# A change to a kernel

A Trainium2 kernel in raw Bass. Each change is traced through the code before it is run; then its result is given, and at the end why.

## The inputs

From the reference program:

~~~python
kernel_name = 'mk_gnn_preln_d2_gnn_r64_59b6d0'
~~~

The reference program's inputs, by name, type and shape:

~~~text
x: float32 [100000, 64]
src: int32 [50000]
dst: int32 [50000]
edge_attr_32: float32 [50000, 32]
L0_gnn_u: float32 [16, 1]
L0_gnn_W1: float32 [97, 128]
L0_gnn_b1: float32 [128]
L0_gnn_W2: float32 [128, 64]
L0_gnn_b2: float32 [64]
L1_gnn_W: float32 [64, 64]
L1_gnn_b: float32 [64]
~~~

## The kernel

This version passes the check below. Parts that the changes do not touch are left out, as marked.

~~~python
from contextlib import ExitStack
import concourse.bass as bass
from concourse import mybir
F32 = mybir.dt.float32
I32 = mybir.dt.int32
U32 = mybir.dt.uint32
BF16 = mybir.dt.bfloat16
F16 = mybir.dt.float16
ALU = mybir.AluOpType
ACT = mybir.ActivationFunctionType
AX = mybir.AxisListType
P = 128
N = 100000
E = 50000
FE = 32
D = 64
HID = 128
EPS = 1e-5
COLS = 512
POS = P * COLS
BT = 4
BLK = BT * P
BLOCKS = -(-E // BLK)
PAIRS = BLOCKS // 2
STEP = 1024
UNIT = 128
PER = 8
WP = 112
CONST = (126, 127)
AHEAD = 2
REC = 66
KEY = 64
GROUPS = 800
SPAN = 12
LAST = BLOCKS * PER
PAD = GROUPS * UNIT
DUMMY = STEP
ROWS = BLOCKS * STEP + DUMMY
HALF_E = E // 2
# ... lines 40 to 45 left out
HRING = 2
RRING = 4
WRING = 4
# ... lines 49 to 54 left out
assert HRING * STEP <= SPAN * GROUPS // 2
def valid(n):
    return 0 <= n < BLOCKS
def build(nc, x, src, dst, edge_attr, u, W1, b1, W2, b2, W, b, out):
# ... lines 59 to 61 left out
    recs = [nc.dram_tensor(f"records{s}", [(BLOCKS + 1) * BLK, REC], F32).ap() for s in range(2)]
    with ExitStack() as ctx:
# ... lines 64 to 67 left out
        def sem(name):
            return ctx.enter_context(nc.semaphore(name))
        def several(name, k):
            return [sem(f"{name}_{b_}") for b_ in range(k)]
        def two(name):
            return several(name, 2)
        ident = sb("ident", [P, P])
        one = sb("one", [P, P])
        one_b = sb("one_b", [P, P], BF16)
        pos_i = sb("pos_i", [P, COLS], I32)
        pos_f = sb("pos_f", [P, COLS])
        next_pos = sb("next_pos", [P, COLS])
        low_i = sb("low_i", [P, COLS], I32)
        dummy_f = sb("dummy_f", [P, COLS])
        prow_i = sb("prow_i", [P, P], I32)
        flip = sb("flip", [P, 7, P])
        psign_i = sb("psign_i", [P, 1], I32)
        psign = sb("psign", [P, 1])
        eps_t = sb("eps_t", [P, 1])
# ... lines 87 to 93 stand in the diff
        limit_i = sb("limit_i", [1, GROUPS], I32)
        limit = sb("limit", [1, GROUPS])
        pad_rec = sb("pad_rec", [P, DUMMY // P * D])
        w1_s = sb("w1_s", [96, HID])
        w1u = sb("w1u", [P, 1])
        b1_s = sb("b1_s", [P, 1])
        u_s = sb("u_s", [P, 1])
        w2_s = sb("w2_s", [P, D])
        b2_bc = sb("b2_bc", [P, D])
        w_s = sb("w_s", [D, 2 * D])
        b_bc = sb("b_bc", [P, D])
        wb_s = sb("wb_s", [D + 1, D])
        wd = sb("wd", [P, 2, D])
        bias_z = sb("bias_z", [P, 1])
        r0 = sb("r0", [P, P])
        c_neg = sb("c_neg", [P, D])
        added_rows = sb("added_rows", [P, D])
# ... lines 111 to 134 left out
        dn_f = sb("dn_f", [P, COLS])
        ds_f = sb("ds_f", [P, COLS])
# ... lines 137 to 143 left out
        bound = sb("bound", [P, SPAN])
        bound_u = sb("bound_u", [P, SPAN])
        signs = sb("signs", [P, SPAN])
        less = sb("less", [P, SPAN + 1])
        in_group = sb("in_group", [P, SPAN], F16)
        shared = sb("shared", [P, SPAN * GROUPS], F16)
        above = shared[:, :].rearrange("p (k g) -> p k g", g=GROUPS)
        shared_f = shared[:, :].bitcast(F32)
        sign_out = sb("sign_out", [P, COLS])
        over = sb("over", [1, GROUPS])
        over2 = sb("over2", [1, GROUPS])
        start_row = [sb(f"start_row{s}", [1, GROUPS], I32) for s in range(2)]
        start_f = sb("start_f", [1, GROUPS])
        wrong = sb("wrong", [P, 6])
# ... lines 158 to 162 left out
        c_rows = [sb(f"c_rows{b_}", [96, 2 * BLK]) for b_ in range(2)]
        feats = [sb(f"feats{b_}", [96, BLK]) for b_ in range(2)]
        carry = sb("carry", [96, 1])
        hid = [sb(f"hid{b_}", [P, BLK]) for b_ in range(2)]
        dn_i, ds_i = hid[0][:, :].bitcast(I32), hid[1][:, :].bitcast(I32)
        rec = [sb(f"rec{b_}", [P, BT, REC]) for b_ in range(RRING)]
        win = [sb(f"win{b_}", [P, 8, REC]) for b_ in range(WRING)]
        rel = [sb(f"rel{b_}", [P, PER]) for b_ in range(2)]
        hot0 = [sb(f"oneh{b_}", [P, PER // 2, 3, UNIT]) for b_ in range(HRING)]
        hot1 = [shared_f[:, STEP * b_:STEP * (b_ + 1)].rearrange("p (s n) -> p s n", n=UNIT) for b_ in range(HRING)]
        din = [sb(f"din{b_}", [P, 2, BLK]) for b_ in range(2)]
        dout = [sb(f"dout{b_}", [P, 2, BLK]) for b_ in range(ORING)]
# ... lines 175 to 182 left out
        gagg = sb("gagg", [D + 1, BLK])
        p_g = [ps(f"p_g{b_}", [P, BLK]) for b_ in range(2)]
        p_z = [ps(f"p_z{b_}", [P, BLK]) for b_ in range(2)]
        p_m = [ps(f"p_m{b_}", [P, BLK]) for b_ in range(2)]
        p_t = ps("p_t", [P, COLS])
        p_u = ps("p_u", [P, COLS])
        p_e = [[p_t, p_u], [p_t, p_u, p_z[1]]]
        p_d = [[p_m[0]], [p_m[0], p_z[0]]]
        p_s = [(p_t, p_u), p_m]
        nodes = p_m[1][:, 0:2 * UNIT]
        s_w = sem("weights_loaded")
        s_const = sem("constants_made")
        s_pool = sem("pool_step")
        s_v = sem("vector_step")
        s_src = sem("src_loaded")
        s_pad = sem("pads_set")
        s_dpad = sem("dst_pads_set")
        s_dstl = sem("dst_loaded")
        s_dplane = sem("dst_planes")
        s_dturn = sem("dst_turned")
        s_dcols = sem("dst_columns")
        s_bound = sem("bounds_made")
# ... lines 205 to 211 stand in the diff
        s_fast = sem("choice_made")
        table_ok = sem("table_ok")
        s_tail = sem("tail_filled")
        s_tt = two("to_turn")
        s_pt = two("pe_turned")
        s_pw = sem("pe_weights")
        s_flip = sem("flips_counted")
        s_keys = sem("keys_made")
        s_gi = sem("gather_indices_ready")
        s_col = sem("sorted_columns_copied")
        s_row = sem("rows_ready")
        s_rw = sem("rows_written")
        s_wts = sem("weights_ready")
        pool_blocks = sem("pool_blocks")
        pe_blocks = sem("pe_blocks")
        sp_steps = sem("sp_steps")
        s_r0 = sem("r0_ready")
        s_preset = sem("windows_preset")
# ... lines 230 to 263 left out
        def win_count(k):
            return sum(16 * PER // (2 if j < BLOCKS else 1) for j in range(k % WRING, k + 1, WRING))
# ... lines 266 to 282 left out
        def rec_rows(side, n):
            return recs[side][BLK * n:BLK * (n + 1), :].rearrange("(p t) r -> p (t r)", t=BT)
        @block.sync
        def _(sp):
# ... lines 287 to 304 left out
            sp.wait_ge(s_dpad, 1)
            full = E // COLS
            for t, a in ((dn_i, dst), (ds_i, src)):
                sp.dma_start(t[0:full, :], as_rows(a[0:full * COLS])).then_inc(s_dstl, 16)
                sp.dma_start(t[full:full + 1, 0:E - full * COLS], as_row(a[full * COLS:E])).then_inc(s_dstl, 16)
            sp.dma_start(pair[0:full - 1, :], as_rows(dst[COLS - 1:COLS - 1 + (full - 1) * COLS])[:, 0:2]).then_inc(s_dstl, 16)
            sp.dma_start(pair[full - 1:full, :], as_row(dst[full * COLS - 1:full * COLS + 1])).then_inc(s_dstl, 16)
            sp.wait_ge(s_const, 1)
            for s in range(2):
                sp.dma_start(recs[s][BLOCKS * BLK:, :].rearrange("(p t) r -> p (t r)", t=BT), pad_rec[:, 0:BT * REC]).then_inc(s_tail, 16)
# ... lines 315 to 323 left out
            def windows(side, m):
                g = BLOCKS * side + m
                starts = start_row[side][0:1, PER * m:PER * (m + 1) if side == 0 else PER * m + PER // 2]
                _, at = nc.values_load_multi_w_load_instructions(starts, engines=[mybir.EngineType.SP], min_val=0, max_val=E,
                                                                 skip_runtime_bounds_check_because="each start is a count of rows, lowered to its limit on the chip")
                for n in range(AHEAD + 1) if m == 0 else [min(m + AHEAD, BLOCKS - 1)]:
# ... lines 330 to 333 left out
                for q in range(PER // 2):
                    if side == 0:
                        sp.dma_start(win[g % WRING][0:WP, 2 * q:2 * q + 2, :],
                                     recs[side][bass.ds(at[2 * q], 2 * WP), :].rearrange("(a p) r -> p a r", a=2)).then_inc(win_in[g % WRING], 16)
                    else:
                        sp.dma_start(win[g % WRING][0:WP, q, :], recs[side][bass.ds(at[q], WP), :]).then_inc(win_in[g % WRING], 16)
# ... lines 340 to 350 left out
            for k in range(2):
                for r in range(3):
                    sp.dma_start(c_rows[k][FE * r:FE * (r + 1), :],
                                 rows_src[r, 2 * BLK * k:2 * BLK * (k + 1)].partition_broadcast(FE)).then_inc(rows_in[k], 16)
            for n in range(BLOCKS + SRC_PUT + 2):
                if n == SRC_WIN:
                    sp.wait_ge(s_preset, WRING)
# ... lines 358 to 367 left out
            sp.sem_inc(table_ok, 1)
# ... lines 369 to 379 left out
            with sp.Else():
                def dense(side, table, to):
                    def step(n):
# ... lines 383 to 391 left out
                        sp.sem_inc(sp_steps, 1)
# ... lines 393 to 395 left out
                def load_records(side):
                    with nc.sync.Fori(0, BLOCKS) as n:
                        sp.dma_start(rec[0][:, :, 0:D], recs[side][bass.ds(BLK * n, BLK), 0:D].rearrange("(p t) d -> p t d", t=BT)).then_inc(g_row_in[side], 16)
                        sp.wait_ge(g_sent[side], 16 * BT * (n + 1))
                        sp.sem_inc(sp_steps, 1)
# ... lines 401 to 415 left out
                with nc.sync.Fori(0, BLOCKS) as n:
                    sp.dma_start(c_rows[0][0:D, 0:BLK], rows_dst[0, bass.ds(BLK * n, BLK)].partition_broadcast(D)).then_inc(g_c, 16)
                    sp.wait_ge(g_rec, n + 1)
                    sp.dma_start(recs[1][bass.ds(BLK * n, BLK), 0:D].rearrange("(p t) d -> p t d", t=BT), whole[:, :, :]).then_inc(g_stored, 16)
                    sp.wait_ge(g_stored, 16 * (n + 1))
                    sp.sem_inc(sp_steps, 1)
                load_records(1)
        @block.gpsimd
        def _(pool):
            g = nc.gpsimd
            step = [0]
            def link(ins):
                step[0] += 1
                ins.then_inc(s_pool, 1)
                pool.wait_ge(s_pool, step[0])
            link(g.iota(pos_i[:, :], [[1, COLS]], base=0, channel_multiplier=COLS))
            link(g.iota(psign_i[:, :], [[1, 1]], base=0, channel_multiplier=1))
            link(g.iota(prow_i[:, :], [[1, P]], base=0, channel_multiplier=0))
            for m in range(7):
                g.iota(flip[:, m, :].bitcast(I32), [[2 ** (6 - m), P]], base=64, channel_multiplier=0).then_inc(s_flip, 1)
            pool.wait_ge(s_flip, 7)
# ... lines 437 to 451 stand in the diff
            link(g.memset(one_b[:, :], 1.0))
            link(g.memset(wrong[:, :], 0.0))
            link(g.memset(pad_rec[:, :], -1.0))
            link(g.memset(gagg[D:D + 1, :], 1.0))
            link(g.memset(wd[:, :, :], 0.0))
            for t in rec:
                link(g.memset(t[:, :, :], 0.0))
            link(g.memset(ident[:, :], 0.0))
            link(g.memset(less[:, 0:1], 0.0))
            g.affine_select(out=ident[:, :], in_=ident[:, :], compare_op=ALU.not_equal, fill=1.0, base=0,
                                 pattern=[[-1, P]], channel_multiplier=1).then_inc(s_const, 1)
            pool.wait_ge(s_const, 1)
# ... lines 464 to 496 stand in the diff
                for t in range(BT):
                    g.indirect_dma_start(
                        out=xa[n % XRING][:, t, 0:FE], out_offset=None, in_=edge_attr,
                        in_offset=bass.IndirectOffsetOnAxis(ap=gi[0][:, BT * n + t:BT * n + t + 1], axis=0)).then_inc(gathered[n % XRING], 16)
            def gather_x(n):
                k = BLOCKS + n
                if n < XRING:
                    pool.wait_ge(turned, k - XRING + 1)
                else:
                    pool.wait_ge(h_ok, n - XRING + 1)
                for t in range(BT):
                    g.indirect_dma_start(
                        out=xa[k % XRING][:, t, :], out_offset=None, in_=T,
                        in_offset=bass.IndirectOffsetOnAxis(ap=gi[1][:, BT * n + t:BT * n + t + 1], axis=0)).then_inc(gathered[k % XRING], 16)
            pool.wait_ge(s_gi, 1)
            for n in range(BLOCKS):
                gather_attr(n)
# ... lines 514 to 516 left out
            for r, t in enumerate(hot1):
                g.tensor_copy(t[96:P, :, :], ident[96:P, CONST[1]:CONST[1] + 1].unsqueeze(2).to_broadcast([P - 96, PER, UNIT])).then_inc(s_preset1, 1)
# ... lines 519 to 525 left out
            with pool.Else():
                def scatter(side, table):
                    with g.Fori(0, BLOCKS) as n:
                        pool.wait_ge(g_row_ok[side], n + 1)
                        pool.sem_inc(pool_blocks, 1)
                        for t in range(BT):
                            g.indirect_dma_start(
                                out=table, out_offset=bass.IndirectOffsetOnAxis(ap=stage_i[:, t:t + 1], axis=0),
                                in_=whole[:, t, :], in_offset=None, compute_op=ALU.add).then_inc(g_sent[side], 16)
                    pool.wait_ge(g_sent[side], 16 * BT * BLOCKS)
                scatter(0, T)
                with g.Fori(0, BLOCKS) as n:
                    pool.wait_ge(g_edge, n + 1)
                    pool.sem_inc(pool_blocks, 1)
                    for t in range(BT):
                        g.indirect_dma_start(
                            out=source_i[:, t:t + 1], out_offset=None, in_=src.rearrange("(e a) -> e a", a=1),
                            in_offset=bass.IndirectOffsetOnAxis(ap=stage_i[:, t:t + 1], axis=0)).then_inc(g_source, 16)
                    pool.wait_ge(g_source, 16 * BT * (n + 1))
                    pool.sem_inc(pool_blocks, 1)
                    for t in range(BT):
                        g.indirect_dma_start(
                            out=xa[0][:, t, :], out_offset=None, in_=T,
                            in_offset=bass.IndirectOffsetOnAxis(ap=source_i[:, t:t + 1], axis=0)).then_inc(g_x, 16)
                scatter(1, out)
        @block.scalar
        def _(act):
            s = nc.scalar
            def count_below(plane):
                for k in range(SPAN):
                    last = s.activation(sign_out[:, :], plane[:, :], ACT.Sign, bias=bound[:, k:k + 1], scale=-1.0,
                                        accum_out=signs[:, k:k + 1])
                    last.then_inc(s_signs, 1)
                    signs_n[0] += 1
# ... lines 560 to 568 stand in the diff
            last.then_inc(s_dcols, 1)
            act.wait_ge(s_base, 1)
            for h, row in enumerate(p_s[1]):
# ... lines 572 to 577 stand in the diff
                    last = s.activation(xa[n % XRING][:, t, FE:2 * FE], xa[n % XRING][:, t, 0:FE], ACT.Copy,
                                        scale=share[:, BT * n + t:BT * n + t + 1])
                last.then_inc(scaled, 1)
            def upper_windows(m):
                g = BLOCKS + m
                starts = start_row[1][0:1, PER * m + PER // 2:PER * (m + 1)]
                _, at = nc.values_load_multi_w_load_instructions(starts, engines=[mybir.EngineType.Activation], min_val=0, max_val=E,
                                                                 skip_runtime_bounds_check_because="each start is a count of rows, lowered to its limit on the chip")
                for n in range(AHEAD + 1) if m == 0 else [min(m + AHEAD, BLOCKS - 1)]:
                    stored = BLOCKS + n
                    act.wait_ge(rec_out[stored % RRING], 16 * (stored // RRING + 1))
                act.wait_ge(expanded, g - WRING + 1)
                for q in range(PER // 2):
                    s.dma_start(win[g % WRING][0:WP, PER // 2 + q, :], recs[1][bass.ds(at[q], WP), :]).then_inc(win_in[g % WRING], 16)
            def load_rows(k):
                act.wait_ge(feats_ok, 2 * k - 2)
                for r in range(3):
                    s.dma_start(c_rows[k % 2][FE * r:FE * (r + 1), :],
                                rows_src[r, 2 * BLK * k:2 * BLK * (k + 1)].partition_broadcast(FE)).then_inc(rows_in[k % 2], 16)
            def hidden(n):
# ... lines 598 to 600 left out
                s.activation(hid[n % 2][:, :].rearrange("p (t n) -> p n t", n=P), p_z[n % 2][:, :].rearrange("p (n t) -> p n t", t=BT),
                             ACT.Relu, bias=bias_z[:, :]).then_inc(hid_ok, 1)
            def record(side, n):
# ... lines 604 to 607 left out
                s.copy(rec[k % RRING][:, :, KEY], rn[side][:, BT * n:BT * (n + 1)])
                s.copy(rec[k % RRING][:, :, 0:D], delta(k)).then_inc(copied, 1)
# ... lines 610 to 613 left out
            def from_columns(to, of):
                return s.copy(to[:, :].rearrange("c (n t) -> c t n", t=BT), of[:, :].rearrange("c (t n) -> c t n", n=P))
# ... lines 616 to 628 left out
            for n in range(BLOCKS + SRC_REC):
# ... lines 630 to 635 left out
                if n == 3:
                    act.wait_ge(s_base, 2)
                    for h, row in enumerate(p_s[0]):
                        last = s.copy(start_f[:, 400 * h:400 * (h + 1)], row[0:1, 0:400])
                    last.then_inc(s_near, 1)
# ... lines 641 to 643 left out
            def deviation(n):
                act.wait_ge(var_ok, n + 1)
                s.activation(sd[n % 2][:, :], mv[n % 2][:, :, 1], ACT.Sqrt, bias=eps_t[:, :]).then_inc(sd_ok, 1)
            def normalize(n):
# ... lines 648 to 651 left out
                for t in range(BT):
                    last = s.activation(hn[n % 2][:, t, :], xa[k % XRING][:, t, :], ACT.Relu,
                                        bias=nmr[n % 2][:, t:t + 1], scale=rstd[n % 2][:, t:t + 1])
                last.then_inc(h_ok, 1)
            def take_turned(n):
# ... lines 657 to 659 left out
                s.copy(agg[n % 2][:, :], p_g[n % 2][:, 0:2 * P]).then_inc(hts_ok, 1)
# ... lines 661 to 674 left out
            with act.Else():
                with s.Fori(0, BLOCKS) as n:
                    act.wait_ge(g_var, n + 1)
                    s.activation(sd[0][:, :], mv[0][:, :, 1], ACT.Sqrt, bias=eps_t[:, :]).then_inc(g_sd, 1)
                    act.wait_ge(g_norm, n + 1)
                    for t in range(BT):
                        last = s.activation(hn[0][:, t, :], xa[0][:, t, :], ACT.Relu,
                                            bias=nmr[0][:, t:t + 1], scale=rstd[0][:, t:t + 1])
                    last.then_inc(g_h, 1)
        @block.vector
        def _(dve):
            step = [0]
            v = nc.vector
            def link(ins):
                step[0] += 1
                ins.then_inc(s_v, 1)
                dve.wait_ge(s_v, step[0])
# ... lines 692 to 695 left out
            link(v.tensor_scalar(psign[:, :], psign_i[:, :], -2.0, 1.0, ALU.mult, ALU.add))
# ... lines 697 to 699 left out
            link(v.tensor_scalar(flip[:, :, :], gray, -2.0, 1.0, ALU.mult, ALU.add))
            def halves_first():
                link(v.tensor_scalar(half_a[:, :].rearrange("p (q n) -> p q n", n=P), flip[:, 6:7, :].to_broadcast([P, BT, P]), -0.5, 0.5, ALU.mult, ALU.add))
            def row_of_empty():
                dve.wait_ge(s_w, 192)
                link(v.scalar_tensor_tensor(bias_z[:, :], w1u[:, :], u_s[:, 0:1], b1_s[:, :], ALU.mult, ALU.add))
                v.tensor_scalar(r0[:, :], bias_z[:, :].to_broadcast([P, P]), 0.0, None, ALU.max).then_inc(s_r0, 1)
                v.tensor_scalar(relub[:, :], b_bc[:, :], 0.0, None, ALU.max)
            def weights_turned():
# ... lines 709 to 713 left out
                link(v.tensor_tensor(c_bc[:, :], p_g[0][:, 0:D], b2_bc[:, :], ALU.add))
            def positions():
                v.tensor_copy(pos_f[:, :], pos_i[:, :])
                link(v.tensor_scalar(srcs_i[:, :], pos_i[:, :], DUMMY - 1, None, ALU.bitwise_and))
                link(v.tensor_scalar(dummy_f[:, :], srcs_i[:, :], float(BLOCKS * STEP), None, ALU.add))
                link(v.tensor_scalar(next_pos[:, :], pos_f[:, :], 1.0, None, ALU.add))
            def three_parts(row, at):
                link(v.tensor_copy(part_b[0][:, :], row[:, :]))
                link(v.tensor_tensor(part_f[0][:, :], row[:, :], part_b[0][:, :], ALU.subtract))
                link(v.tensor_copy(part_b[1][:, :], part_f[0][:, :]))
                link(v.tensor_tensor(part_f[1][:, :], part_f[0][:, :], part_b[1][:, :], ALU.subtract))
                link(v.tensor_scalar(part_f[1][:, :], part_f[1][:, :], ident[:, at + 2:at + 3], None, ALU.mult))
                link(v.scalar_tensor_tensor(part_f[2][:, :], part_b[1][:, :], ident[:, at + 1:at + 2], part_f[1][:, :], ALU.mult, ALU.add))
                link(v.scalar_tensor_tensor(part_f[1][:, :], part_b[0][:, :], ident[:, at + 0:at + 1], part_f[2][:, :], ALU.mult, ALU.add))
            def constant_c():
                three_parts(c_neg, 0)
                link(v.tensor_copy(nc3[:, :, :], part_f[1][:, :].unsqueeze(1).to_broadcast([P, BT, D])))
            def constant_rows():
                link(v.tensor_scalar(part_f[1][:, :], c_bc[:, :], ident[:, CONST[0]:CONST[0] + 1], None, ALU.mult))
                link(v.scalar_tensor_tensor(added_rows[:, :], b_bc[:, :], ident[:, CONST[1]:CONST[1] + 1], part_f[1][:, :], ALU.mult, ALU.add))
                v.tensor_copy(rowmax[:, :], eps_t[:, :]).then_inc(s_wts, 1)
            def bounds(first_node_i):
                link(v.tensor_scalar(low_node_i[:, 0:1], first_node_i, 7, None, ALU.logical_shift_right))
                link(v.tensor_copy(low_node[:, :], low_node_i[:, 0:1]))
                link(v.tensor_scalar(bound_u[:, :], span_f[:, :], low_node[:, 0:1], None, ALU.add))
                v.tensor_scalar(bound[:, :], bound_u[:, :], float(UNIT), UNIT / 2 - 0.5, ALU.mult, ALU.add).then_inc(s_bound, 1)
            def rows_above():
                for k in range(SPAN):
                    v.tensor_scalar(above[:, k, :], group_of[:, :], bound_u[:, k:k + 1], None, ALU.is_gt)
# ... lines 743 to 748 stand in the diff
                v.tensor_tensor(start_row[0][:, :], start_f[:, :], limit[:, :], ALU.min).then_inc(s_start, 1)
                link(v.scalar_tensor_tensor(over2[:, 0:last], start_f[:, 0:last], float(WP), limit[:, 1:last + 1], ALU.add, ALU.min))
                link(v.tensor_tensor(over[:, 0:last], start_f[:, 1:last + 1], over2[:, 0:last], ALU.is_gt))
                v.reduce_sum(wrong[0:1, 0:1], over[:, 0:last], AX.X)
                link(v.tensor_scalar(wrong[0:1, 4:5], start_f[:, last:last + 1], float(E), None, ALU.not_equal))
            def beside_turn(t):
                if t == 0:
                    dve.wait_ge(s_const, 1)
# ... lines 757 to 763 stand in the diff
                elif t == 6:
                    full = E // COLS
                    v.tensor_tensor(wrong[0:full, 3:4], pair[0:full, 1:2], pair[0:full, 0:1], ALU.is_lt)
                elif t == 4:
                    halves_first()
                elif t == 5:
                    row_of_empty()
                elif t == 7:
                    weights_turned()
                elif t == 8:
                    constant_c()
                elif t == 9:
# ... lines 776 to 785 stand in the diff
                link(v.scalar_tensor_tensor(tile[:, :], tile[:, :], -1024, tm[:, :].bitcast(I32), ALU.bitwise_and, ALU.bitwise_or))
                link(v.tensor_tensor(tile[:, :], tile[:, :], td[:, :].bitcast(I32), ALU.bitwise_or))
            def encode():
                v.tensor_scalar(td[:, :], node_i[:, :], 2.0, float(HIGH_ADD - LOW_TOP), ALU.mult, ALU.add)
                link(v.tensor_scalar(ka[:, :], node_i[:, :], -1.0, float(LOW_TOP), ALU.mult, ALU.add))
                link(v.scalar_tensor_tensor(tm[:, :], node_i[:, :], float(SPLIT), td[:, :], ALU.is_ge, ALU.mult))
                link(v.tensor_tensor(kb[:, :].bitcast(I32), ka[:, :], tm[:, :], ALU.add))
                link(v.scalar_tensor_tensor(ka[:, :].bitcast(I32), kb[:, :].bitcast(I32), LOW, low_i[:, :], ALU.logical_shift_left, ALU.bitwise_or))
                link(v.tensor_scalar(kb[:, :], ka[:, :], psign[:, :], None, ALU.mult))
            def pairs(tile, d):
                w = tile[:, :].rearrange("p (n t d) -> p n t d", t=2, d=d)
                return w[:, :, 0, :], w[:, :, 1, :]
            def mirror(tile, m):
                w = tile[:, :].rearrange("p (n m) -> p n m", m=m)
                return w[:, :, 0:m // 2], w[:, :, m // 2:m][:, :, ::-1]
            def sort(to_turn, turned_by, beside=lambda t: None):
                keys = [kb, ka]
                half = [half_a, half_b]
# ... lines 804 to 819 left out
                def exchange_halves(d, of=None, half_of=None, last=False, turned_next=False):
# ... lines 821 to 832 left out
                    v.tensor_tensor(apart, hlo, hhi, ALU.subtract).then_inc(s_v, 1)
# ... lines 834 to 837 left out
                    low_half = v.tensor_tensor(to_hlo, hhi, first, ALU.add)
                    if of is not None:
                        link(low_half)
                    finish(v.tensor_tensor(to_hhi, hlo, first, ALU.subtract), last)
# ... lines 842 to 847 left out
                for k in range(10, 17):
# ... lines 849 to 851 left out
                    link(v.tensor_tensor(keys[1][:, :].rearrange("c (b p) -> c b p", p=P),
                                         p_t[:, :].rearrange("c (b p) -> c b p", p=P),
                                         flip[:, k - 10:k - 9, :].to_broadcast([P, BT, P]), ALU.mult))
# ... lines 855 to 873 left out
            def decode(side):
                link(v.tensor_scalar(srcs_i[:, :], sorted_in[:, :].bitcast(I32), 2 ** LOW - 1, None, ALU.bitwise_and))
                link(v.scalar_tensor_tensor(gidx_f[:, :], half_a[:, :], float(HALF_E), srcs_i[:, :], ALU.mult, ALU.add))
                v.tensor_scalar(gidx_f[:, :], gidx_f[:, :], float(E - 1), None, ALU.min).then_inc(s_tt[side], 1)
                link(v.tensor_scalar(node_i[:, :].bitcast(U32), sorted_in[:, :].bitcast(U32), LOW, None, ALU.logical_shift_right))
                v.tensor_scalar(nodef[:, :], node_i[:, :], -1.0, float(LOW_TOP), ALU.mult, ALU.add)
                link(v.tensor_scalar(td[:, :], node_i[:, :], 2.0, -float(HIGH_ADD + LOW_TOP), ALU.mult, ALU.add))
                link(v.scalar_tensor_tensor(td[:, :], node_i[:, :], float(2 ** 16), td[:, :], ALU.is_ge, ALU.mult))
                link(v.tensor_tensor(nodef[:, :], nodef[:, :], td[:, :], ALU.add))
                v.tensor_scalar(side_out[:, 0:1], nodef[:, COLS - 1:COLS], 1.0, None, ALU.add)
                v.tensor_scalar(side_out[:, 1:2], nodef[:, 0:1], 1.0, None, ALU.add).then_inc(s_tt[side], 1)
# ... lines 885 to 887 left out
            def prepare(side, ka, kb):
                dve.wait_ge(s_pt[side], 16)
                link(v.tensor_scalar(side_in[:, :], p_u[:, 258:260], -1.0, None, ALU.add))
# ... lines 891 to 893 left out
                if side == 0:
                    link(v.scalar_tensor_tensor(kb[:, :], tm[:, :], 0.5, pos_f[:, :], ALU.is_lt, ALU.mult))
                    v.reduce_max(rowmax[:, :], kb[:, :], AX.X).then_inc(s_tt[side], 1)
                    v.memset(pmax[:, 0:1], 0.0)
                    link(v.tensor_scalar(td[:, :], tm[:, :], 2.0, -1.0, ALU.mult, ALU.add))
# ... lines 899 to 903 left out
                v.tensor_tensor(ends[:, 0:COLS - 1], nodef[:, 0:COLS - 1], nodef[:, 1:COLS], ALU.not_equal)
                link(v.tensor_tensor(ends[:, COLS - 1:COLS], nodef[:, COLS - 1:COLS], side_in[:, 1:2], ALU.not_equal))
                if side == 0:
# ... lines 907 to 909 left out
                    link(v.scalar_tensor_tensor(kb[:, :], ka[:, :], -1.0, next_pos[:, :], ALU.mult, ALU.add))
                    v.reciprocal(ha[:, :], kb[:, :]).then_inc(s_tt[side], 1)
                    dve.wait_ge(s_tt[side], 19)
                    v.tensor_scalar(hb[:, :], ha[:, :], -1.0, 1.0, ALU.mult, ALU.add).then_inc(s_row, 1)
                link(v.tensor_tensor(ka[:, :], nodef[:, :], dummy_f[:, :], ALU.subtract))
                v.tensor_tensor(ka[:, :], ka[:, :], ends[:, :], ALU.mult)
                link(v.scalar_tensor_tensor(kb[:, :], nodef[:, :], 1.0, ends[:, :], ALU.add, ALU.mult))
                v.tensor_scalar(kb[:, :], kb[:, :], -1.0, None, ALU.add)
                v.tensor_tensor(ka[:, :], ka[:, :], dummy_f[:, :], ALU.add).then_inc(s_tt[side], 1)
# ... lines 919 to 932 left out
            def scans(n):
# ... lines 934 to 940 left out
                f, c, at = feats[n % 2], c_rows[n // 2 % 2], BLK * (n % 2)
                first = carry[:, 0:1] if n == 0 else feats[(n - 1) % 2][:, BLK - 1:BLK]
                v.tensor_tensor_scan(f[0:64, :], c[0:64, at:at + BLK], p_g[n % 2][0:64, :], first[0:64],
                                     ALU.mult, ALU.add)
                v.tensor_tensor_scan(f[64:96, :], c[64:96, at:at + BLK], p_g[n % 2][0:32, :], first[64:96],
                                     ALU.min, ALU.max).then_inc(feats_ok, 1)
            def relative(side, m):
                k = BLOCKS * side + m
                dve.wait_ge(win_in[k % WRING], win_count(k))
                if side == 0:
                    v.tensor_tensor(rel[k % 2][0:WP, :].rearrange("p (q a) -> p q a", a=2),
                                    win[k % WRING][0:WP, :, KEY].rearrange("p (q a) -> p q a", a=2),
                                    base_f[0:WP, PER * m:PER * (m + 1):2].unsqueeze(2).to_broadcast([WP, PER // 2, 2]),
                                    ALU.subtract).then_inc(rel_ok, 1)
                else:
                    v.tensor_tensor(rel[k % 2][0:WP, :], win[k % WRING][0:WP, :, KEY], base_f[0:WP, PER * m:PER * (m + 1)],
                                    ALU.subtract).then_inc(rel_ok, 1)
            def onehots(side, m):
# ... lines 959 to 961 left out
                elif side == 1:
                    dve.wait_ge(s_preset1, HRING)
                dve.wait_ge(rel_ok, k + 1)
                near = rel[k % 2][0:WP, :]
                if side == 1:
                    v.tensor_tensor(hot1[m % HRING][0:WP, :, :], nodes[0:WP, 0:UNIT].unsqueeze(1).to_broadcast([WP, PER, UNIT]),
                                    near.unsqueeze(2).to_broadcast([WP, PER, UNIT]), ALU.is_equal).then_inc(hot_ok, 1)
                    return
                hot, near = hot0[m % HRING], near.rearrange("p (q a) -> p q a", a=2)
                v.tensor_tensor(hot[0:WP, :, 0:2, :].rearrange("p q s n -> p q (s n)"), nodes[0:WP, :].unsqueeze(1).to_broadcast([WP, PER // 2, 2 * UNIT]),
                                near[:, :, 0].unsqueeze(2).to_broadcast([WP, PER // 2, 2 * UNIT]), ALU.is_equal)
                v.tensor_tensor(hot[0:WP, :, 2, :], nodes[0:WP, UNIT:2 * UNIT].unsqueeze(1).to_broadcast([WP, PER // 2, UNIT]),
                                near[:, :, 1].unsqueeze(2).to_broadcast([WP, PER // 2, UNIT]), ALU.is_equal).then_inc(hot_ok, 1)
            def add_dense(side, m):
                k, pair_, b_ = BLOCKS * side + m, m // 2, m % 2
                dve.wait_ge(expanded, k + 1)
                if b_ == 0:
                    dve.wait_ge(d_in[side][pair_ % 2], 16 * (pair_ // 2 + 1) + (16 if side == 0 and pair_ == PAIRS - 1 else 0))
                    if pair_ >= ORING:
                        dve.wait_ge(d_out[side][pair_ % ORING], 16 * (pair_ // ORING))
                to = p_e[side][m % len(p_e[side])]
                if side == 0:
                    ins = v.tensor_tensor(dout[pair_ % ORING][:, b_, :], to[:, :], din[pair_ % 2][:, b_, :], ALU.add)
# ... lines 985 to 990 stand in the diff
                    scans(n)
                if valid(n - SRC_ADD):
                    add_dense(0, n - SRC_ADD)
# ... lines 994 to 999 stand in the diff
                    group_starts()
                    v.reduce_sum(wrong1[:, :], wrong[:, :], AX.X).then_inc(s_wrong, 1)
                if n == 5:
                    dve.wait_ge(s_wsum, 1)
                    v.tensor_scalar(fast[:, :], p_u[0:1, COLS - 1:COLS], 0.0, None, ALU.is_equal).then_inc(s_fast, 1)
            dve.wait_ge(table_ok, 1)
            dve.wait_ge(s_fast, 1)
            links = step[0]
            with dve.If(dve.value_load(fast[0:1, 0:1], min_val=0, max_val=1)):
                def moments(n):
                    k = BLOCKS + n
                    dve.wait_ge(gathered[k % XRING], 16 * BT * (k // XRING + 1))
                    for t in range(BT):
                        last = v.bn_stats(stat[n % 2][:, t, :], xa[k % XRING][:, t, :])
                    last.then_inc(stat_ok, 1)
                    dve.wait_ge(stat_ok, n + 1)
                    for t in range(BT):
# ... lines 1017 to 1037 left out
            with dve.Else():
                step[0] = links
                dve.wait_ge(s_col, 2)
                def dense(side, row):
                    def step(n, parts=1):
                        dve.wait_ge(g_dense_in[side], 16 * (n + parts))
                        v.tensor_tensor(dout[0][:, 0, :].rearrange("p (q d) -> p q d", d=D),
                                        din[0][:, 0, :].rearrange("p (q d) -> p q d", d=D),
                                        row[:, :].unsqueeze(1).to_broadcast([P, 2 * BT, D]), ALU.add).then_inc(g_dense_ok[side], 1)
# ... lines 1047 to 1071 left out
                with v.Fori(0, BLOCKS) as n:
# ... lines 1073 to 1089 left out
                    v.tensor_tensor_scan(gagg[0:D, :], c_rows[0][0:D, 0:BLK], p_g[0][0:D, :], carry[0:D, 0:1],
                                         ALU.mult, ALU.add).then_inc(g_agg, 1)
                    dve.wait_ge(g_agg, n + 1)
                    v.tensor_copy(carry[0:D, :], gagg[0:D, BLK - 1:BLK]).then_inc(g_carry, 1)
                    dve.wait_ge(g_y, n + 1)
                    v.scalar_tensor_tensor(whole[:, :, :], p_m[0][:, 0:BT * D].rearrange("p (t d) -> p t d", d=D), 0.0,
                                           relub[:, :].unsqueeze(1).to_broadcast([P, BT, D]),
                                           ALU.max, ALU.subtract).then_inc(g_rec, 1)
# ... lines 1098 to 1103 left out
        def _(pe):
# ... lines 1105 to 1107 left out
            def turn(to, of):
                for q in range(BT):
                    last = tr(to[:, q * P:(q + 1) * P], of[:, q * P:(q + 1) * P], ident[:, :])
                return last
            def turn_columns(to, of):
                for t in range(BT):
                    last = tr(to[:, t * P:(t + 1) * P], of[:, t::BT], ident[:, :])
                return last
            def sum_starts(side, nth):
                pe.wait_ge(s_above, nth)
                for h, row in enumerate(p_s[side]):
                    for k in range(SPAN):
                        last = mm(row[0:1, 0:400], in_group[:, k:k + 1], above[:, k, 400 * h:400 * (h + 1)],
                                  start=k == 0, stop=k == SPAN - 1)
                last.then_inc(s_base, 1)
            def sort_turns(to_turn, turned_by, between):
                for t, which in enumerate(turn_from):
# ... lines 1125 to 1130 left out
            pe.wait_ge(s_dplane, 1)
            turn_columns(p_z[0], ds_f)
            turn_columns(p_z[1], dn_f).then_inc(s_dturn, 1)
            def between_turns(t):
                if t == 7:
                    sum_starts(1, 1)
                elif t == 5:
                    pe.wait_ge(s_r0, 1)
                    mm(p_g[0][:, 0:D], r0[:, :], w2_s[:, :], start=True, stop=True)
                    tr(p_g[1][:, 0:D], w_s[:, :], ident[0:D, 0:D]).then_inc(s_pw, 1)
# ... lines 1141 to 1149 left out
            tr(p_u[0:1, 0:P], rowmax[:, :], ident[:, :]).then_inc(s_pt[0], 1)
# ... lines 1151 to 1158 left out
            pe.wait_ge(s_wts, 1)
            pe.wait_ge(s_dcols, 1)
            def keep_busy(bank):
                for h in range(2):
                    mm(bank[:, :], one_b[:, :], one_b[:, :].unsqueeze(1).to_broadcast([P, BT, P]), start=True, stop=True)
            def turn_attr(n):
# ... lines 1165 to 1167 left out
                for t in range(BT):
                    last = tr(p_g[n % 2][0:2 * FE, t::BT], xa[n % XRING][:, t, :], ident[:, :])
# ... lines 1170 to 1184 left out
            def expand(side, m):
# ... lines 1186 to 1193 left out
                if side == 1:
                    for s in range(PER):
                        last = mm(to[:, D * s:D * (s + 1)], hot1[m % HRING][:, s, :], win[k % WRING][:, s, 0:D], start=True, stop=True)
                    last.then_inc(expanded, 1)
                    return
                for q in range(PER // 2):
                    for t, parts in enumerate((((0, 0),), ((1, 0), (2, 1)))):
                        for j, (s, a) in enumerate(parts):
                            last = mm(to[:, (2 * q + t) * D:(2 * q + t + 1) * D], hot0[m % HRING][:, q, s, :], win[k % WRING][:, 2 * q + a, 0:D],
# ... lines 1203 to 1220 left out
            with pe.If(pe.value_load(fast[0:1, 0:1], min_val=0, max_val=1)):
                def turn_h(n):
# ... lines 1223 to 1225 left out
                    for h in range(2):
                        last = tr(p_g[n % 2][:, P * h:P * (h + 1)], hn[n % 2][:, 2 * h:2 * h + 2, :].rearrange("p t d -> p (t d)"), ident[:, :])
# ... lines 1228 to 1243 left out
            with pe.Else():
# ... lines 1245 to 1249 left out
                with nc.tensor.Fori(0, BLOCKS) as n:
                    pe.wait_ge(g_h, n + 1)
                    pe.sem_inc(pe_blocks, 1)
                    for t in range(BT):
                        last = tr(p_g[0][0:D, t::BT], hn[0][:, t, :], ident[:, :])
# ... lines 1255 to 1276 left out
~~~

## The check

Each version is built for the chip and then run in the instruction-level simulator with its race detector on. The run must end, and the outputs must be finite and agree with the reference within bounds. A version can fail by a data race, a semaphore race, a deadlock, NaN or inf, wrong values, a read of memory that it has not written, or a refusal by the build. The simulator fills memory that was never written with NaN and refuses most reads of bytes that still belong to an earlier tile.

## Change 1, to the kernel above

~~~diff
--- before.py
+++ after.py
@@ -87,7 +87,6 @@
         shifted = sb("shifted", [P, P + 2])
         node_of = sb("node_of", [P, 2 * UNIT], BF16)
         base_i = sb("base_i", [P, GROUPS], I32)
-        node_i16 = base_i[:, 0:2 * UNIT]
         base_f = sb("base_f", [P, GROUPS])
         group_of = sb("group_of", [P, GROUPS], F16)
         span_f = sb("span_f", [P, SPAN])
@@ -205,7 +204,11 @@
         s_signs = sem("signs_summed")
         s_above = sem("above_made")
         s_near = sem("dst_starts_read")
-        s_rows1 = sem("dst_starts_checked")
+        s_numbers = sem("numbers_counted")
+        s_cast = sem("numbers_cast")
+        s_dcast = sem("dst_nodes_cast")
+        s_steps = sem("steps_above_dst")
+        s_hot0 = sem("src_onehots_preset")
         s_base = sem("starts_summed")
         s_wrong = sem("wrong_counted")
         s_wsum = sem("wrong_summed")
@@ -437,15 +440,11 @@
             link(g.memset(dn_i[:, :], PAD))
             g.memset(ds_i[:, :], 0).then_inc(s_dpad, 1)
             pool.wait_ge(s_dpad, 1)
+            g.iota(base_i[:, :], [[1, GROUPS]], base=0, channel_multiplier=0).then_inc(s_numbers, 1)
+            pool.wait_ge(s_numbers, 1)
+            g.iota(limit_i[:, :], [[BLK, GROUPS // PER], [0, PER]], base=(AHEAD + 1) * BLK - 2 * WP, channel_multiplier=0).then_inc(s_numbers, 1)
+            pool.wait_ge(s_numbers, 2)
             pool.wait_ge(s_keys, 1)
-            link(g.iota(node_i16[:, :], [[1, 2 * UNIT]], base=0, channel_multiplier=0))
-            link(g.tensor_copy(node_of[:, :], node_i16[:, :]))
-            link(g.iota(base_i[:, :], [[UNIT, GROUPS]], base=0, channel_multiplier=0))
-            link(g.tensor_copy(base_f[:, :], base_i[:, :]))
-            link(g.iota(limit_i[:, :], [[BLK, GROUPS // PER], [0, PER]], base=(AHEAD + 1) * BLK - 2 * WP, channel_multiplier=0))
-            link(g.tensor_copy(limit[:, :], limit_i[:, :]))
-            link(g.iota(base_i[:, :], [[1, GROUPS]], base=0, channel_multiplier=0))
-            link(g.tensor_copy(group_of[:, :], base_i[:, :]))
             link(g.tensor_scalar(span_f[:, :], prow_i[:, 0:SPAN], 0.5, None, ALU.add))
             link(g.memset(eps_t[:, :], EPS))
             link(g.memset(one[:, :], 1.0))
@@ -464,33 +463,12 @@
             link(g.memset(shifted[:, :], 0.0))
             link(g.affine_select(out=shifted[:, :], in_=shifted[:, :], compare_op=ALU.not_equal, fill=1.0, base=1,
                                  pattern=[[-1, P + 2]], channel_multiplier=1))
-            pool.wait_ge(s_dstl, 96)
-            link(g.tensor_copy(dn_f[:, :], dn_i[:, :]))
-            g.tensor_copy(ds_f[:, :], ds_i[:, :]).then_inc(s_dplane, 1)
-            pool.wait_ge(s_dplane, 1)
             pool.wait_ge(s_bound, 1)
-            for k in range(SPAN):
-                link(g.tensor_scalar(above[:, k, :], group_of[:, :], bound_u[:, k:k + 1], None, ALU.is_gt))
             pool.wait_ge(s_signs, SPAN)
             link(g.tensor_scalar(less[:, 1:SPAN + 1], signs[:, :], 0.5, COLS / 2, ALU.mult, ALU.add))
-            g.tensor_tensor(in_group[:, :], less[:, 1:SPAN + 1], less[:, 0:SPAN], ALU.subtract).then_inc(s_above, 1)
-            pool.wait_ge(s_near, 1)
-            link(g.tensor_tensor(over2[:, :], limit[:, :], start_f[:, :], ALU.subtract))
-            link(g.tensor_scalar(over[:, :], over2[:, :], 0.0, None, ALU.max))
-            link(g.tensor_tensor(over[:, :], limit[:, :], over[:, :], ALU.subtract))
-            link(g.tensor_copy(start_row[1][:, :], over[:, :]))
-            link(g.tensor_scalar(over2[:, :], over2[:, :], 0.0, None, ALU.is_lt))
-            link(g.tensor_tensor(over[:, 0:LAST], start_f[:, 1:LAST + 1], start_f[:, 0:LAST], ALU.subtract))
-            link(g.tensor_scalar(over[:, 0:LAST], over[:, 0:LAST], float(WP), None, ALU.is_gt))
-            g.tensor_tensor(over[:, 0:LAST], over[:, 0:LAST], over2[:, 0:LAST], ALU.add).then_inc(s_rows1, 1)
-            pool.wait_ge(s_wts, 1)
-            for t in hot0:
-                link(g.memset(t[96:P, :, :, :], 0.0))
-                link(g.tensor_copy(t[96:P, :, 0:2, :], ident[96:P, CONST[0]:CONST[0] + 1].unsqueeze(2).unsqueeze(3).to_broadcast([P - 96, PER // 2, 2, UNIT])))
-            for r, t in enumerate(win):
-                link(g.memset(t[96:P, :, :], 0.0))
-                g.tensor_copy(t[96:P, :, 0:D], added_rows[96:P, :].unsqueeze(1).to_broadcast([P - 96, PER, D])).then_inc(s_preset, 1)
-                pool.wait_ge(s_preset, r + 1)
+            link(g.tensor_tensor(in_group[:, :], less[:, 1:SPAN + 1], less[:, 0:SPAN], ALU.subtract))
+            pool.wait_ge(s_steps, 2 * SPAN)
+            pool.sem_inc(s_above, 1)
             def gather_attr(n):
                 if n >= XRING:
                     pool.wait_ge(turned, n - XRING + 1)
@@ -560,9 +538,25 @@
                     if k < SPAN - 1:
                         act.wait_ge(s_signs, signs_n[0])
             signs_n = [0]
-            act.wait_ge(s_dplane, 1)
+            act.wait_ge(s_numbers, 2)
+            s.copy(group_of[:, :], base_i[:, :]).then_inc(s_cast, 1)
+            act.wait_ge(s_dpad, 1)
+            act.wait_ge(s_dstl, 96)
+            s.copy(dn_f[:, :], dn_i[:, :]).then_inc(s_dcast, 1)
+            s.copy(ds_f[:, :], ds_i[:, :]).then_inc(s_dplane, 1)
+            act.wait_ge(s_dcast, 1)
             act.wait_ge(s_bound, 1)
             count_below(dn_f)
+            act.wait_ge(s_cast, 1)
+            for k in range(SPAN):
+                s.activation(above[:, k, :], group_of[:, :], ACT.Sign, bias=bound_u[:, k:k + 1], scale=-1.0).then_inc(s_steps, 1)
+            act.wait_ge(s_steps, SPAN)
+            for k in range(SPAN):
+                s.activation(above[:, k, :], above[:, k, :], ACT.Relu, scale=-1.0).then_inc(s_steps, 1)
+            s.copy(node_of[:, :], base_i[:, 0:2 * UNIT])
+            s.copy(limit[:, :], limit_i[:, :])
+            s.activation(base_f[:, :], base_i[:, :], ACT.Copy, scale=float(UNIT)).then_inc(s_cast, 1)
+            act.wait_ge(s_cast, 2)
             act.wait_ge(s_dturn, 1)
             for to, of in ((gi[1], p_z[0]), (rn[1], p_z[1])):
                 last = s.copy(to[:, :].rearrange("c (n t) -> c t n", t=BT), of[:, :].rearrange("c (t n) -> c t n", n=P))
@@ -572,6 +566,14 @@
                 last = s.copy(start_f[:, 400 * h:400 * (h + 1)], row[0:1, 0:400])
             last.then_inc(s_near, 1)
             act.wait_ge(s_wts, 1)
+            for t in hot0:
+                s.copy(t[96:P, :, 0:2, :], ident[96:P, CONST[0]:CONST[0] + 1].unsqueeze(2).unsqueeze(3).to_broadcast([P - 96, PER // 2, 2, UNIT]))
+                last = s.copy(t[96:P, :, 2, :], ident[96:P, 0:1].unsqueeze(2).to_broadcast([P - 96, PER // 2, UNIT]))
+            last.then_inc(s_hot0, 1)
+            act.wait_ge(s_hot0, 1)
+            for r, t in enumerate(win):
+                s.copy(t[96:P, :, 0:D], added_rows[96:P, :].unsqueeze(1).to_broadcast([P - 96, PER, D])).then_inc(s_preset, 1)
+                act.wait_ge(s_preset, r + 1)
             def scale_attr(n):
                 act.wait_ge(gathered[n % XRING], 16 * BT * (n // XRING + 1))
                 for t in range(BT):
@@ -743,6 +745,15 @@
                 dve.wait_ge(s_signs, SPAN * 2)
                 link(v.tensor_scalar(less[:, 1:SPAN + 1], signs[:, :], 0.5, COLS / 2, ALU.mult, ALU.add))
                 v.tensor_tensor(in_group[:, :], less[:, 1:SPAN + 1], less[:, 0:SPAN], ALU.subtract).then_inc(s_above, 1)
+            def dst_group_starts():
+                dve.wait_ge(s_near, 1)
+                dve.wait_ge(s_cast, 2)
+                v.tensor_tensor(start_row[1][:, :], start_f[:, :], limit[:, :], ALU.min)
+                v.tensor_tensor(over2[:, :], start_f[:, :], limit[:, :], ALU.is_gt)
+                link(v.tensor_tensor(over[:, 0:LAST], start_f[:, 1:LAST + 1], start_f[:, 0:LAST], ALU.subtract))
+                link(v.scalar_tensor_tensor(over[:, 0:LAST], over[:, 0:LAST], float(WP), over2[:, 0:LAST], ALU.is_gt, ALU.add))
+                link(v.reduce_sum(wrong[0:1, 1:2], over[:, 0:LAST], AX.X))
+                link(v.tensor_scalar(wrong[0:1, 5:6], start_f[:, LAST:LAST + 1], float(E), None, ALU.not_equal))
             def group_starts():
                 last = LAST
                 dve.wait_ge(s_near, 2)
@@ -757,7 +768,7 @@
                     dve.wait_ge(s_dstl, 96)
                     bounds(dn_i[:, 0:1])
                 elif t == 1:
-                    dve.wait_ge(s_dplane, 1)
+                    dve.wait_ge(s_dcast, 1)
                     link(v.tensor_tensor(ends[:, 1:COLS], dn_f[:, 1:COLS], dn_f[:, 0:COLS - 1], ALU.is_lt))
                 elif t == 3:
                     link(v.reduce_sum(wrong[:, 2:3], ends[:, 1:COLS], AX.X))
@@ -776,10 +787,6 @@
                     constant_rows()
                 elif t == 11:
                     positions()
-                elif t == 13:
-                    dve.wait_ge(s_rows1, 1)
-                    v.reduce_sum(wrong[0:1, 1:2], over[:, 0:LAST], AX.X)
-                    v.tensor_scalar(wrong[0:1, 5:6], start_f[:, LAST:LAST + 1], float(E), None, ALU.not_equal)
             def permute(tile, up, down):
                 v.tensor_scalar(tm[:, :].bitcast(I32), tile[:, :], 2 ** down - 1, up, ALU.bitwise_and, ALU.logical_shift_left)
                 link(v.tensor_scalar(td[:, :].bitcast(I32), tile[:, :], down, 2 ** up - 1, ALU.logical_shift_right, ALU.bitwise_and))
@@ -985,6 +992,7 @@
                 else:
                     ins = v.scalar_tensor_tensor(dout[pair_ % ORING][:, b_, :], to[:, :], 0.0, din[pair_ % 2][:, b_, :], ALU.max, ALU.add)
                 ins.then_inc(added, 1)
+            dve.wait_ge(s_cast, 2)
             link(v.tensor_copy(nodes, node_of[:, :]))
             for n in range(BLOCKS + SRC_ADD):
                 if valid(n):
@@ -994,6 +1002,8 @@
                 if valid(n - SRC_HOT):
                     relative(0, n - SRC_HOT)
                     onehots(0, n - SRC_HOT)
+                if n == 0:
+                    dst_group_starts()
                 if n == 1:
                     rows_above()
                 if n == 3:
~~~

### Trace

1. The hunks in order.
- `node_i16` removed.
- Semaphore `s_rows1` replaced by `s_numbers`, `s_cast`, `s_dcast`, `s_steps`, `s_hot0`.
- Pool: iotas of `base_i` and `limit_i` moved earlier. Casts to `node_of`, `base_f`, `limit`, `group_of` removed.
- Pool: casts to `dn_f` and `ds_f`, the `above` loop, the start checks and the `hot0`/`win` presets removed. `s_above` becomes a `sem_inc` after `s_steps`.
- ACT: gains all casts, `above` by Sign then Relu, and the presets.
- DVE: new `dst_group_starts` called at `n == 0`. The `t == 13` branch with its wait on `s_rows1` removed. `t == 1` waits `s_dcast`. `s_cast >= 2` is waited for before the copy into `nodes`.

2. Numbers. Pool issues the `base_i` iota (`s_numbers` 1), then the `limit_i` iota (2). ACT waits 2, then copies `group_of` with `s_cast` 1. `base_i` now holds 0..799 and is not rewritten, so `node_of` from columns 0:256 is 0..255 and `base_f` with scale 128 is 0, 128, ..., 102272. Those match the old values. `limit` and `node_of` are issued on ACT before `base_f`, whose increment takes `s_cast` to 2. ScalarE's queue is strict FIFO in the Trainium skill's PSUM page, so `s_cast` 2 covers all three.

3. Destination planes. ACT waits `s_dpad` 1 and `s_dstl` 96, casts `dn_f` (`s_dcast`) and `ds_f` (`s_dplane`). It waits `s_dcast` before `count_below(dn_f)`. PE waits `s_dplane`, which also follows the `dn_f` cast. DVE reads `dn_f` after `s_dcast`. Every reader has its wait.

4. Is `above` the same? For k = 0, bias `bound_u` is an integer plus 0.5. Sign(bound_u - group) is -1 for a group above and +1 below, never 0. Relu with scale -1 gives 1 and 0. Groups up to 799 are exact in fp16. The first 12 writes bring `s_steps` to 12, ACT waits 12, and the in-place pass goes to 24. Pool waits 24, after `in_group` has been linked, then raises `s_above` to 1. PE's `sum_starts(1, 1)` therefore sees both operands.

5. Can DVE's later `bounds` for the source overwrite `bound_u` while ACT reads it? PE runs `sum_starts(1, 1)` at t = 7 and waits `s_above` there. Any turn after it needs all 24 steps, and DVE waits for those turns. That closes `bound_u`, `signs` and `less`. It says nothing about ACT's work after the Relu loop, so the new `s_cast` wait before `nodes` has a real purpose.

6. Deadlock? ACT needs the iotas, loads, `s_bound` (DVE t = 0), then gives the steps. Pool needs `s_signs` 12 and the steps. PE at t = 7 needs `s_above`. ACT's `s_wts` comes from DVE in t = 8..10 or so, after PE has passed t = 7. No cycle appears.

7. Presets. `hot0` parts 0:2 take ident column 126, and part 2 takes column 0, which is zero on partitions 96..127. `win` gets only 0:D on 96..127. PE reads columns 0:D, and KEY is read only on 0:112, so the missing zeroes beyond D matter to nobody. SP waits `s_preset` 4, which follows `s_hot0`. DVE reaches its first one-hot after `win_in`, hence after both presets. The broadcasts [32,4,2,128] and [32,4,128] are legal shapes for ACT.

8. `dst_group_starts` values. min(start, limit) equals the old limit - max(limit - start, 0). `over2` is start > limit, as before. `over` is (difference > 112) + `over2`, linked before the `reduce_sum`. `start_f` is rewritten by ACT only after `s_base` 2, which needs the second `s_above`, from DVE after `n == 0`. The `start_row[1]` write precedes `s_start` on DVE, so SP is covered; ACT's `upper_windows` follows its own `s_base` 2 wait. These places close.

9. Which waits left with `t == 13`? The old chain was: ACT copies `start_f` from `p_s[1]` and raises `s_near`; pool waits `s_near` 1 and later raises `s_rows1`; DVE waits `s_rows1` during the sort. So DVE was behind ACT's PSUM read before the sort ended. Now the first printed DVE wait on `s_near` is in `dst_group_starts`, inside the loop.

10. What does DVE touch between those two places? `p_s = [(p_t, p_u), p_m]`, so `p_s[1]` is `p_m[0]` and `p_m[1]`. ACT's h = 1 copy reads `p_m[1][0:1, 0:400]` into `start_f[400:800]`. `nodes = p_m[1][:, 0:2 * UNIT]`, the same bank, columns 0..255. DVE executes `dve.wait_ge(s_cast, 2)` and then `link(v.tensor_copy(nodes, node_of[:, :]))`, before the loop and before `s_near`. Columns 0..255 of partition 0 are read by ACT and written by DVE.

11. Does another wait order them? `s_cast` 2 is raised before ACT's waits on `s_dturn` and `s_base`, so it is too early. PE's t = 8 and later turns prove PE's sums are done, not that ACT has read them. `s_dcols` also precedes ACT's read. The printed part of `prepare` waits on `s_pt` and on DVE's own `s_tt` count. `scaled` and `s_preset` follow the read, but the printed users come in or after the loop. Lines 885 to 932 are partly left out, so an unseen wait for ACT is possible; the added `s_cast` wait would have been needless if one were there.

12. Consequence on the chip: a late ACT read would take node numbers for start counts, and a simultaneous access would be a bank collision in the same bank and quadrant, which the Trainium skill's PSUM page describes as a hardware error. In usual timing ACT finishes early, so values could look right, but an order-based detector would still flag the pair.

13. Weighing: casts, `above`, presets and start arithmetic hold. The one fault found is the unordered pair on `p_m[1]`, ACT's `start_f` copy against DVE's `nodes` write, left open when the `s_rows1` wait went. It is met just before the main loop. The forecast is a data race, with a remaining doubt for the lines left out.

Verdict before the run: it fails with a data race (chance of passing: 27 in 100).

### Result

The version failed with a data race.

~~~text
PsumBankConflict: PSUM bank conflict (core 0): DVE WRITE(p_m1) and the earlier Activation READ(p_m1) both use PSUM bank 5, partitions 0-31, and nothing orders them: the earlier instruction is Activation instruction #46 and engine DVE is only synchronized with Activation instructions through #42.
Prior Instruction I-10296 : ACT TensorCopy out=[dt.float32@start_f_set+400:[[800, 1], [1, 400]]] in=[dt.float32@p_m1_set:[[512, 1], [1, 400]]]  update:S[dst_starts_read]++1
Current Instruction I-17339 : DVE TensorCopy wait:S[numbers_cast]>=2 out=[dt.float32@p_m1_set:[[512, 128], [1, 256]]] in=[dt.bfloat16@node_of_set:[[256, 128], [1, 256]]]  update:S[vector_step]++1
~~~

## Trying a fix

Steps 9 to 11 found this fault: Activation #46 is the h = 1 `start_f` copy from `p_m[1]`, `s_cast` 2 reaches only #42, the `base_f` cast, and DVE's `nodes` write needs `s_near` 1 in front of it.

~~~diff
--- before.py
+++ after.py
@@ -994,4 +994,5 @@
                 ins.then_inc(added, 1)
             dve.wait_ge(s_cast, 2)
+            dve.wait_ge(s_near, 1)
             link(v.tensor_copy(nodes, node_of[:, :]))
             for n in range(BLOCKS + SRC_ADD):
~~~

`s_near` rises with the h = 1 copy, so DVE's write to bank 5 now follows both ACT reads of `p_m`. ACT reaches that copy through `s_dturn` and `s_base` 1, which need nothing that DVE does after the sort, so no cycle appears; the same wait in `dst_group_starts` is then already met. The doubt left is a second unordered pair inside the loop or in the left-out lines, where the old `s_rows1` wait may have carried more. Chance of passing: 77 in 100.

The patched version passed the check.

The pass confirms that `s_near` 1 ahead of the `nodes` copy orders the pair, and the detector reports no further fault; the patched version was not run on a chip. The patch cures the fault. It gives up the overlap of ACT's `start_f` copies with DVE's `nodes` write, and part of that overlap was the fault. The wait kept in `dst_group_starts` is now redundant. The doubt about left-out lines in the loop did not come true in this run.

## Why change 1 failed

The rule is that two engines' accesses to one PSUM bank and quadrant need an order between them, a read against a write included. It comes from the message and the Trainium skill's PSUM page, which makes a real overlap an error with wrong data. Before the change, the chain from `s_near` through Pool to `s_rows1` and DVE's `t == 13` branch protected the `nodes` write. Whether ACT can be that late on a chip was not tried.

The trace in hindsight. Steps 9 to 11 decided it, and they hold. Step 11 rested partly on left-out lines, and its remark that the `s_cast` wait "would have been needless" otherwise was inference; the message settles that doubt. The patched version's pass shows that the check found nothing in the casts, presets and `above` steps weighed in steps 2 to 8.

To carry over. When a check moves between engines and its semaphore goes, list every later access, read or write, that the old wait also ordered, on the waiting engine and on engines ordered through it. Include accesses through PSUM aliases such as `nodes`, and see that each one still has an order, by the new wait or by another chain.
